# A change to a kernel

A Trainium2 kernel in Tile. Each change is traced through the code before it is run; then its result is given, and at the end why.

## The reference

~~~python
import numpy as np
import jax
import jax.numpy as jnp
def _softmax(x, axis=-1):
    return jax.nn.softmax(x, axis=axis)
def _gelu(x):
    return jax.nn.gelu(x, approximate=True)
def _silu(x):
    return jax.nn.silu(x)
def _sigmoid(x):
    return jax.nn.sigmoid(x)
def _layernorm(x, axis=-1, eps=1e-05):
    m = jnp.mean(x, axis=axis, keepdims=True)
    v = jnp.var(x, axis=axis, keepdims=True)
    return (x - m) / jnp.sqrt(v + eps)
def _scatter_add(tgt, idx, src, axis=0):
    return tgt.at[idx].add(src)
def _segment_sum(src, seg, n):
    return jax.ops.segment_sum(src, seg, n)
kernel_name = 'mk_gnn_preln_d1_gnn_r8_e85c33'
def setup_inputs(seed: int=0):
    np.random.seed(seed)
    _w = jnp.asarray
    def _rec_inputs():
        import jax
        import jax.numpy as jnp
        _gk = jax.random.key(seed)
        x = -6.415e-05 + 1 * jax.random.normal(jax.random.fold_in(_gk, 1), (1250, 1024), jnp.float32)
        src = jax.random.randint(jax.random.fold_in(_gk, 2), (20000,), 0, 1250, jnp.int32)
        dst = jax.random.randint(jax.random.fold_in(_gk, 3), (20000,), 0, 1250, jnp.int32)
        _o = jnp.argsort(dst, stable=True)
        src = src[_o]
        dst = dst[_o]
        edge_type_8 = jax.random.randint(jax.random.fold_in(_gk, 12), (20000,), 0, 8, jnp.int32)
        return (x, src, dst, edge_type_8)
    x, src, dst, edge_type_8 = _rec_inputs()
    def _L0_gnn_setup():
        import jax, jax.numpy as jnp
        import numpy as np
        N, D, R, E = (1250, 1024, 8, 10000)
        def _rgcn(x, edge_index, edge_type, weight, root, bias):
            src, dst = (edge_index[0], edge_index[1])
            msgs = x[src]
            out = x @ root + bias
            n = x.shape[0]
            for r in range(weight.shape[0]):
                mask = (edge_type == r).astype(x.dtype)
                sums = jax.ops.segment_sum(msgs * mask[:, None], dst, num_segments=n)
                cnt = jax.ops.segment_sum(mask, dst, num_segments=n)
                mean = sums / jnp.maximum(cnt, 1.0)[:, None]
                out = out + mean @ weight[r]
            return out
        key = jax.random.key(seed)
        ks = jax.random.split(key, 8)
        s = 1.0 / np.sqrt(D)
        x = jax.random.normal(ks[0], (N, D), dtype=jnp.float32)
        edge_index = jax.random.randint(ks[1], (2, E), 0, N, dtype=jnp.int64)
        edge_type = jax.random.randint(ks[2], (E,), 0, R, dtype=jnp.int64)
        weight = jax.random.normal(ks[3], (R, D, D), dtype=jnp.float32) * s
        root = jax.random.normal(ks[4], (D, D), dtype=jnp.float32) * s
        bias = jnp.zeros((D,), dtype=jnp.float32)
        w_gate = jax.random.normal(ks[5], (2 * D, D), dtype=jnp.float32) * (1.0 / np.sqrt(2 * D))
        b_gate = jnp.zeros((D,), dtype=jnp.float32)
        return {'x': x, 'edge_index': edge_index, 'edge_type': edge_type, 'weight': weight, 'root': root, 'bias': bias, 'w_gate': w_gate, 'b_gate': b_gate}
    _L0_gnn_all = _L0_gnn_setup()
    _L0_gnn_in = {k: v for k, v in _L0_gnn_all.items() if k in ('weight', 'root', 'bias', 'w_gate', 'b_gate')}
    del _L0_gnn_all
    return {'x': x, 'src': src, 'dst': dst, 'edge_type_8': edge_type_8, 'L0_gnn_weight': _L0_gnn_in['weight'], 'L0_gnn_root': _L0_gnn_in['root'], 'L0_gnn_bias': _L0_gnn_in['bias'], 'L0_gnn_w_gate': _L0_gnn_in['w_gate'], 'L0_gnn_b_gate': _L0_gnn_in['b_gate']}
def reference(x, src, dst, edge_type_8, L0_gnn_weight, L0_gnn_root, L0_gnn_bias, L0_gnn_w_gate, L0_gnn_b_gate):
    import jax
    import jax.numpy as jnp
    def _L0_gnn_ref(x, edge_index, edge_type, weight, root, bias, w_gate, b_gate):
        import jax, jax.numpy as jnp
        import numpy as np
        N, D, R, E = (1250, 1024, 8, 10000)
        def _rgcn(x, edge_index, edge_type, weight, root, bias):
            src, dst = (edge_index[0], edge_index[1])
            msgs = x[src]
            out = x @ root + bias
            n = x.shape[0]
            for r in range(weight.shape[0]):
                mask = (edge_type == r).astype(x.dtype)
                sums = jax.ops.segment_sum(msgs * mask[:, None], dst, num_segments=n)
                cnt = jax.ops.segment_sum(mask, dst, num_segments=n)
                mean = sums / jnp.maximum(cnt, 1.0)[:, None]
                out = out + mean @ weight[r]
            return out
        u = _rgcn(x, edge_index, edge_type, weight, root, bias)
        z = jnp.concatenate([u, x], axis=1) @ w_gate + b_gate
        h = jnp.tanh(u) * z + x * (1.0 - z)
        return h
    edge_index = jnp.stack([src, dst])
    h = jnp.maximum(_layernorm(x, axis=-1), 0.0)
    x = x + _L0_gnn_ref(h, edge_index, edge_type_8, L0_gnn_weight, L0_gnn_root, L0_gnn_bias, L0_gnn_w_gate, L0_gnn_b_gate)
    return x
_drawn_inputs = setup_inputs
def setup_inputs(seed=0):
    import zlib
    import numpy as np
    out = dict(_drawn_inputs(seed))
    spreads = {'L0_gnn_bias': (0.0, 0.1), 'L0_gnn_b_gate': (0.0, 0.1)}
    factors = {}
    for name, (base, spread) in spreads.items():
        noise = np.random.default_rng([zlib.crc32(name.encode()), seed]).standard_normal(out[name].shape)
        drawn = base * np.exp(spread * noise) if base else spread * noise
        out[name] = jnp.asarray(drawn.astype(out[name].dtype))
    for name, factor in factors.items():
        out[name] = (out[name] * factor).astype(out[name].dtype)
    return out
~~~

## The kernel

This version passes the check below. Parts that the changes do not touch are left out, as marked.

~~~python
from contextlib import ExitStack
from itertools import zip_longest
import concourse.bass as bass
import concourse.tile as tile
from concourse import mybir
from concourse.masks import make_identity
from concourse._compat import with_exitstack
F32 = mybir.dt.float32
BF16 = mybir.dt.bfloat16
I32 = mybir.dt.int32
I16 = mybir.dt.int16
U16 = mybir.dt.uint16
AF = mybir.ActivationFunctionType
OP = mybir.AluOpType
# ... lines 15 to 30 left out
):
# ... lines 32 to 35 left out
    P = 128
    N, D = x.shape
    R = weight.shape[0]
    E = src.shape[0]
    KC = D // P
    KQ = KC // 2
    Q = D // 2
    H = Q // 2
    ND = -(-N // P)
    NP = ND // 2
    NCH = -(-E // P)
    EL = E - (P - 1) * NCH
    G = 2
    R0 = (0, 5, R)
    K = ((28, 14, 13, 12, 11, 10, 9, 8, 7, 6), (20, 10, 8, 7, 7, 6, 5, 5, 4, 3))
    INDEXED = 3
# ... lines 52 to 61 stand in the diff
    NHI = G * ND
    FAR = 1 << 20
    CG = 4
    WIN = 64
    BEFORE = -4000
    GOT = 5
    UB = 4
    LATE = 4
    IDLE = 12
    A11, A12, A22, S1, S2, S3, S4 = range(7)
    A21 = S3
    ORDER = (A11, A12, S2, S3, S1, S4, A22)
    no_wait = mybir.DependencyQuery.ANY_SYNC
    def nrows(d):
        return min(P, N - d * P)
    def block(d):
        return slice(d * P, d * P + nrows(d))
    const = ctx.enter_context(tc.tile_pool(name="const", bufs=1))
    keep = ctx.enter_context(tc.tile_pool(name="keep", bufs=1))
    wpool = ctx.enter_context(tc.tile_pool(name="wpool", bufs=1))
    rows = ctx.enter_context(tc.tile_pool(name="rows", bufs=4))
    dram = ctx.enter_context(tc.tile_pool(name="dram", bufs=1, space=bass.MemoryType.DRAM))
    psum = ctx.enter_context(tc.tile_pool(name="psum", bufs=1, space=bass.MemoryType.PSUM))
    h_dram = dram.tile([N, D], F32, name="h_dram")
    u_dram = [dram.tile([N, D], F32, name=f"u_dram{g}") for g in range(G - 1)]
# ... lines 87 to 93 stand in the diff
    table_more = dram.tile([G * KEYS * MORE, 1], I32, name="table_more")
    edges_dram = dram.tile([3, P, NCH], F32, name="edges_dram")
    lefts_dram = dram.tile([7, P, KQ * Q], F32, name="lefts_dram")
    val_dram = dram.tile([G, KEYS], F32, name="val_dram")
    node_dram = [dram.tile([KEYS, 1], I32, name=f"node_dram{g}") for g in range(G)]
    def bank():
        return psum.tile([P, 512], F32, name="ps", bufs=4)
    def touch(b):
        of = ident.bitcast(BF16)[:, :P]
# ... lines 103 to 109 left out
    class Factors:
        def __init__(self, w, old=None):
            self.w, self.old = w, old
        def load(self, i, j, to, queue=None, k=slice(0, KQ)):
# ... lines 114 to 117 left out
        def load_first(self, k=slice(0, KQ)):
# ... lines 119 to 129 left out
            self.of = {A11: p["b11"], A12: p["b21"], S4: p["b22"], S1: p["t1"], S2: p["t2"],
                       S3: p["t3"], A22: p["t4"]}
# ... lines 132 to 224 left out
        def add(p, a, b, fresh=False, last=True):
# ... lines 226 to 350 left out
        t = [rows.tile([P, D], F32, name="row") for _ in range(4)]
# ... lines 352 to 361 left out
        for _ in range(len(stores) if n is None else n):
# ... lines 363 to 400 left out
    def transposed(aop, part, of, n, relu=False, home=None):
        for half, to in enumerate(((A11, A12), (A21, A22))[part]):
# ... lines 403 to 424 left out
        of = of.bitcast(U16).rearrange("p (h a k r) -> p h a k r", h=2, a=2, r=P)
        for a, to in enumerate(((A11, A12), (A21, A22))[part]):
# ... lines 427 to 431 left out
    def left(aop, parts=range(4)):
# ... lines 433 to 437 left out
    def product(aop, w, to, between=lambda j: None, last=None, pieces=1, second=None, third=None,
# ... lines 439 to 442 left out
        def add(b, i, fresh=False, at=slice(0, Q), ks=range(KQ)):
# ... lines 444 to 508 left out
        elif pieces == 1:
            add(b, A22)
            if last:
                last(b, 0)
            else:
                nc.scalar.copy(c21, b)
        else:
            for j in reversed(range(pieces)):
                at = slice(j * Q // pieces, (j + 1) * Q // pieces)
                b = bank()
                add(b, A22, True, at)
                last(b[:, at], at.start, d[:, at])
        if not lone:
            done()
    mats = [weight[r] for r in range(R)] + [root, w_gate[D:, :], w_gate[:D, :]]
    ROOT = R
    NM = len(mats)
    fac = [Factors(w) for w in mats]
    at_call = [0, 0, 0]
    def step(s, i, between=lambda j: None, second=None):
        if s > 0:
            kind(matrix_of(s), i, between)
            return
        t = [rows.tile([P, D], F32, name="row") for _ in range(2)]
        def beside(j):
            at_call[:] = 0, i, j
            m = matrix_of(1)
            to = {(2, 3): "a", (3, 3): "c", (NP - 1, 2): "b", (NP - 1, 3): "d"}.get((i, j))
            if to:
                m.load(to)
            if (i, j) == (NP - 1, 4):
                inner_sums(m, 0, 0)
            between(j)
        product(h_op[i], fac[s], t, between=beside, second=second, lone=i == NP - 1)
        for part in range(2):
            put(s, i, part, None, t[part])
    steps = iter([(0, i) for i in range(NP)] +
                 [(s, n) for s in range(1, NM - 1) for n in range(7)])
# ... lines 547 to 549 left out
    for _ in range(IDLE - 1):
# ... lines 551 to 553 left out
    node = const.tile([P, G, ND], I32, name="node")
    node_key = const.tile([P, G, ND], I32, name="node_key")
    idx = const.tile([P, G, ND, SLOTS], I32, name="idx")
    rcp = const.tile([P, ND, R], F32, name="rcp")
    w_of = const.tile([P, G, ND, SLOTS], F32, name="w_of")
    most = const.tile([P, 3], F32, name="most")
    ids = const.tile([P, ND], I32, name="ids")
    pos_i = const.tile([P, G, ND], I32, name="pos_i")
    n_pass = const.tile([1, 1], I32, name="n_pass")
    n_over = const.tile([1, 1], I32, name="n_over")
    n_any = const.tile([1, 1], I32, name="n_any")
    n_far = const.tile([1, 1], I32, name="n_far")
    apart = const.tile([P, 1], F32, name="apart")
    h_all = keep.tile([P, NP, 7, KQ, P], F32, name="h_all")
    h_op = [h_all[:, i] for i in range(NP)]
    def rows_of(to, of, at, op=OP.bypass):
# ... lines 570 to 575 stand in the diff
            out=of, out_offset=bass.IndirectOffsetOnAxis(ap=at, axis=0), in_=frm, in_offset=None)
        tc.declare_no_dep(ins.ins, query=no_wait, group=group, reason="rows differ")
        tc.add_to_no_dep_group(group, ins.ins)
    def slot_rows(g, of, to):
        for d in range(ND):
            rows_of(to[:, d, :], of, node_key[:, g, d:d + 1])
    def slot_weights(g, at, w, t, drc):
        n = at.shape[2]
        for r in range(R0[g], R0[g + 1]):
            by, to = rcp[:, :, r], w
            if r > R0[g]:
                by, to = drc, t
                nc.vector.tensor_sub(drc, rcp[:, :, r], rcp[:, :, r - 1])
            nc.vector.scalar_tensor_tensor(to, at, float((r - R0[g]) * N),
                                           by[:, :, None].to_broadcast([P, ND, n]),
                                           op0=OP.is_ge, op1=OP.mult)
            if r > R0[g]:
                nc.vector.tensor_add(w, w, t)
                yield
        nc.vector.scalar_tensor_tensor(w, at, float(FAR), w, op0=OP.is_lt, op1=OP.mult)
    def slot_counts(g, at, t, cum, to):
        n = R0[g + 1] - R0[g]
        nc.vector.memset(cum[:, :, 0:1], float(at.shape[2]))
        for r in range(1, n + 1):
            nc.vector.tensor_single_scalar(t, at, float(r * N), op=OP.is_ge)
            nc.vector.reduce_sum(cum[:, :, r:r + 1], t, axis=AX.X)
            yield
        nc.vector.tensor_sub(to[:, :, R0[g]:R0[g + 1]], cum[:, :, :n], cum[:, :, 1:n + 1])
    table_rows = table.rearrange("(k s) o -> k (s o)", s=SLOTS)
    more_rows = table_more.rearrange("(k s) o -> k (s o)", s=MORE)
    def rows_and_weights(g):
        for d in range(ND):
            ins = nc.gpsimd.indirect_dma_start(
                out=node_dram[g][:, :],
                out_offset=bass.IndirectOffsetOnAxis(ap=pos_i[:, g, d:d + 1], axis=0),
                in_=ids[:, d:d + 1], in_offset=None,
# ... lines 612 to 617 stand in the diff
        nc.gpsimd.dma_start(node[:, g, :], node_dram[g].rearrange("(d p) o -> p (d o)", p=P))
        yield
        yield
        nc.gpsimd.tensor_single_scalar(node_key[:, g, :], node[:, g, :], g * KEYS, op=OP.add)
        for d in range(ND):
            rows_of(idx[:, g, d, :], table_rows, node_key[:, g, d:d + 1])
# ... lines 624 to 626 left out
        of = t[:, o:o + NCH]
        return bass.AP(of.tensor, of.offset, [of.ap[0], (1, m), of.ap[1]])
    def ranks(codes, own, to, same, more, add=False):
        m = same.shape[1]
        own = own[:, None, :].to_broadcast([P, m, NCH])
        for o in range(0, WIN, m):
            nc.vector.tensor_tensor(more if o else same, sliding(codes, o, m), own,
                                    op=OP.is_equal)
            if o:
                nc.vector.tensor_add(same, same, more)
            yield
        while m > 2:
# ... lines 639 to 646 left out
    def out_of_order(codes, a, b):
        nc.vector.tensor_sub(a, codes[:, WIN:], codes[:, WIN - 1:WIN + NCH - 1])
        nc.vector.tensor_sub(b, codes[:, WIN:], codes[:, :NCH])
        nc.vector.scalar_tensor_tensor(a, a, 3.0, b, op0=OP.add, op1=OP.min)
        nc.vector.tensor_reduce(most[:, 2:3], a, axis=AX.X, op=OP.min)
        nc.vector.tensor_single_scalar(most[:, 2:3], most[:, 2:3], 1.5, op=OP.is_lt)
    def places_of(key, rank, to, t):
        nc.vector.scalar_tensor_tensor(t, key, float(SLOTS), rank, op0=OP.mult, op1=OP.add)
        nc.vector.tensor_scalar(to, rank, float(SLOTS), float(FAR), op0=OP.is_ge, op1=OP.mult)
        nc.vector.tensor_add(to, to, t)
    def to_table(row_col, at_i, c):
        ins = nc.gpsimd.indirect_dma_start(
            out=table[:, :],
            out_offset=bass.IndirectOffsetOnAxis(ap=at_i[:, c:c + 1], axis=0),
            in_=row_col[:, c:c + 1], in_offset=None,
# ... lines 662 to 669 stand in the diff
        nc.vector.tensor_single_scalar(val, runs, 2048.0, op=OP.mult)
        val3 = val.rearrange("p (g d) -> p g d", g=G)
        nc.vector.tensor_sub(val3, val3, ids_f[:, None, :].to_broadcast([P, G, ND]))
        nc.gpsimd.dma_start(val_dram.rearrange("g (p d) -> p g d", p=P), val3)
    def larger(of, val, one, junk, to):
        n = of.shape[-1]
        nc.vector.scalar_tensor_tensor(junk[:, :n], of, val, one.to_broadcast([P, n]),
                                       op0=OP.is_gt, op1=OP.mult, accum_out=to)
    room_all = keep.tile([P, 4 * H + 4 * P], F32, name="inner")
    ys_room = [room_all[:, k * Q:(k + 1) * Q] for k in range(2)]
    with ExitStack() as early:
# ... lines 681 to 683 left out
        def load_x(i, part, t=None, pieces=1):
            d = i + part * NP
            n = nrows(d)
            if t is None:
                t = xpool.tile([P, D], F32, name="xt")
            for j in range(pieces):
                at = slice(j * D // pieces, (j + 1) * D // pieces)
                (nc.scalar if j else nc.sync).dma_start(t[:n, at], x[d * P:d * P + n, at])
            return t
        def scratch(i, part):
            return h_op[i][:, 2 * part:2 * part + 2].rearrange("p a k f -> p (a k f)")
        class Normed:
            def __init__(self, d, xt, ht):
                self.d, self.n, self.xt, self.ht = d, nrows(d), xt, ht
# ... lines 698 to 704 left out
            def spread(self):
                n = self.n
                nc.vector.bn_aggr(self.mv[:n], self.st[:n].rearrange("p a b -> p (a b)"))
                nc.scalar.activation(self.sd[:n], self.mv[:n, 1:2], AF.Sqrt, bias=eps[:n])
            def scale(self):
                n = self.n
                nc.vector.reciprocal(self.rs[:n], self.sd[:n])
                nc.vector.scalar_tensor_tensor(self.less[:n], self.mv[:n, 0:1], -1.0, self.rs[:n],
                                               op0=OP.mult, op1=OP.mult)
            def centre(self, parts):
                n = self.n
                nc.vector.reciprocal(self.rs[:n], self.sd[:n])
                for j in range(parts):
                    at = slice(j * D // parts, (j + 1) * D // parts)
                    nc.vector.tensor_scalar(self.ht[:n, at], self.xt[:n, at], self.mv[:n, 0:1],
                                            self.rs[:n], op0=OP.subtract, op1=OP.mult)
            def relu(self, parts=1):
                n = self.n
                for j in range(parts):
                    at = slice(j * D // parts, (j + 1) * D // parts)
                    nc.scalar.activation(self.ht[:n, at], self.xt[:n, at], AF.Relu,
                                         scale=self.rs[:n], bias=self.less[:n])
# ... lines 727 to 750 left out
        x0.append(load_x(0, 1, pieces=2))
# ... lines 752 to 758 left out
        ix0 = first_part.enter_context(tc.tile_pool(name="ix0", bufs=1))
# ... lines 760 to 762 left out
        for name, of, pad in (("dst", dst, 2 * KEYS), ("typ", etype, R), ("src", src, 0)):
# ... lines 764 to 802 left out
        runs = ix1.tile([P, NHI], F32, name="runs")
        codes = ix1.tile([P, WIN + NCH], I16, name="codes")
        def columns():
            for _ in range(3):
                yield
            late = ix0.tile([P, NCH], F32, name="late")
# ... lines 809 to 822 left out
            row = ix0.tile([P, NCH], F32, name="row")
# ... lines 824 to 834 left out
            same, more = [ix0.tile([P, WIN // 4, NCH], BF16, name=name) for name in ("same", "more")]
# ... lines 836 to 853 left out
        def order():
            with tc.tile_pool(name="sort", bufs=1) as sp:
# ... lines 856 to 894 left out
        def norms():
# ... lines 896 to 957 left out
            for part in range(2):
# ... lines 959 to 970 left out
                next(turn_of)
                yield HEAVY
            b4[1].with_x()
            next(turn_of)
            yield
            next(turn_of)
            yield
            left(h_op[4])
# ... lines 979 to 983 left out
        def norms_and_index():
            later = index()
            for heavy in norms():
                if not heavy:
                    next(later)
# ... lines 989 to 992 left out
        while going[0]:
            s, i = next(steps)
            def on(j):
                if going[0]:
                    going[0] = next(todo, 0) is None
            step(s, i, on, second_block if (s, i) == (0, 0) else None)
    with ExitStack() as edges_part:
        gpool = edges_part.enter_context(tc.tile_pool(name="gpool", bufs=GOT))
        upool = edges_part.enter_context(tc.tile_pool(name="upool", bufs=UB))
        small = edges_part.enter_context(tc.tile_pool(name="small", bufs=1))
        drc = small.tile([P, ND], F32, name="drc")
        fresh = [GOT]
        def got():
            t = gpool.tile([P, D], F32, name="got")
            if fresh[0]:
                nc.vector.memset(t, 0.0)
                fresh[0] -= 1
            return t
        def weights(g):
            t_w = got()[:, :ND * SLOTS].rearrange("p (d k) -> p d k", k=SLOTS)
            yield from slot_weights(g, idx[:, g], w_of[:, g], t_w, drc)
        def counts(g):
            t = got()
            yield from slot_counts(
                g, idx[:, g], t[:, :ND * SLOTS].rearrange("p (d k) -> p d k", k=SLOTS),
# ... lines 1018 to 1021 left out
        def add_slot(u, g, d, k, at, w):
            n = nrows(d)
            t = got()
            nc.gpsimd.indirect_dma_start(
                out=t[:n], out_offset=None, in_=y[g][:, :],
                in_offset=bass.IndirectOffsetOnAxis(ap=at[:n, d, k:k + 1], axis=0),
                bounds_check=y[g].shape[0] - 1, oob_is_err=False)
# ... lines 1029 to 1065 stand in the diff
            def to(d, u):
                n = nrows(d)
# ... lines 1068 to 1087 stand in the diff
            for g in range(G):
                for d in range(ND):
                    if K[g][d] < SLOTS:
                        nc.vector.reduce_max(far_k[:, g * ND + d:g * ND + d + 1],
                                             w_of[:, g, d, K[g][d]:], axis=AX.X)
            nc.vector.reduce_max(most[:, 1:2], far_k, axis=AX.X)
            for _ in range(30):
                yield
            while at_call[1:] != [6, 2]:
# ... lines 1097 to 1099 left out
            nc.vector.tensor_single_scalar(beyond, beyond, 0.0, op=OP.is_gt)
# ... lines 1101 to 1103 left out
        def largest(*pairs):
            p = sum_bank("ps_q")
            for k, (of, to) in enumerate(pairs):
                nc.tensor.transpose(p[:1, k * P:(k + 1) * P], of, ident)
            for k, (of, to) in enumerate(pairs):
                nc.vector.reduce_max(to, p[:1, k * P:(k + 1) * P], axis=AX.X)
        def whole(of, to, add, least):
            nc.vector.tensor_scalar(of, of, float(add), float(least), op0=OP.add, op1=OP.max)
            nc.vector.tensor_copy(to, of)
        def passes_over(*more):
            top = const.tile([1, 1], F32, name="top")
            largest((most[:, 0:1], top), *more)
            whole(top, n_over, MORE - SLOTS, 0.0)
            nc.vector.tensor_single_scalar(n_over, n_over, 2, op=OP.arith_shift_right)
        def any_over():
            bad = const.tile([1, 1], F32, name="bad")
# ... lines 1120 to 1130 stand in the diff
            step(s, i)
            s, i = next(steps)
        def beside_group():
            yield
            while at_call[2] != 2:
                yield
            any_over()
            yield
            for g in range(G):
# ... lines 1140 to 1142 left out
        def weights_of_groups():
            as_reciprocals()
            yield
            for g in range(G):
# ... lines 1147 to 1149 left out
        class Passes:
            def __init__(self):
                scratch, edges_of = got(), got()
# ... lines 1153 to 1158 left out
                for k, t in enumerate((self.key_col, row_col, self.done)):
                    nc.gpsimd.dma_start(t, edges_dram[k])
                self.row_col = row_col.bitcast(I32)
                nc.vector.tensor_single_scalar(self.done, self.done, float(-SLOTS), op=OP.add)
                self.far_more = part_of(G * ND * MORE).bitcast(I32)
# ... lines 1164 to 1167 left out
                self.w, self.t = [part_of(ND * MORE).rearrange("p (d k) -> p d k", k=MORE)
                                  for _ in range(2)]
                self.cum, self.more = [part_of(ND * n).rearrange("p (d r) -> p d r", r=n)
                                       for n in (R + 1, R)]
            def to_table(self):
                under, where, done = self.under, self.where, self.done
                nc.gpsimd.dma_start(table_more.rearrange("(p f) o -> p (f o)", p=P), self.far_more)
                nc.vector.tensor_single_scalar(under, done, 0.0, op=OP.is_lt)
                nc.vector.tensor_single_scalar(where, done, float(MORE), op=OP.is_ge)
                nc.vector.tensor_add(under, under, where)
                nc.vector.scalar_tensor_tensor(where, self.key_col, float(MORE), done,
                                               op0=OP.mult, op1=OP.add)
                nc.vector.scalar_tensor_tensor(where, under, float(FAR), where,
                                               op0=OP.mult, op1=OP.add)
                nc.vector.tensor_scalar_max(self.where_i, where, 0.0)
                for c in range(NCH):
                    nc.gpsimd.indirect_dma_start(
# ... lines 1185 to 1187 left out
                        bounds_check=G * KEYS * MORE - 1, oob_is_err=False)
            def next(self):
                nc.vector.tensor_single_scalar(self.done, self.done, float(-MORE), op=OP.add)
        def far_ranks():
            t = got()
            key, row, rank, at, tmp = [t[:, k * NCH:(k + 1) * NCH] for k in range(5)]
            win = t[:, 5 * NCH:].bitcast(I16)[:, :WIN + NCH]
            same, more = [got()[:, :4 * NCH].bitcast(BF16).rearrange("p (m c) -> p m c", c=NCH)
# ... lines 1196 to 1199 left out
            first = codes_dram[:P * NCH].rearrange("(p c) -> p c", c=NCH)
# ... lines 1201 to 1221 left out
        def order_again():
            sizes = (NHI, NHI, NHI, ND, 1, 1)
            t = got()
            runs, val, pos, ids_f, one, part = [
                t[:, sum(sizes[:k]):sum(sizes[:k + 1])] for k in range(len(sizes))]
            nc.vector.tensor_copy(ids_f, ids)
            nc.vector.memset(one, 1.0)
            in_table, is_edge = [
                got()[:, :NHI * SLOTS].rearrange("p (b s) -> p b s", s=SLOTS) for _ in range(2)]
# ... lines 1231 to 1233 left out
            v_bc, junk = got()[:, :KEYS // 2], got().bitcast(BF16)
            for g in range(G):
# ... lines 1236 to 1244 left out
                for _ in rows_and_weights(g):
                    pass
        def counts_over():
            def load(of):
                return nc.values_load(
                    of[0:1, 0:1], min_val=0, max_val=E // MORE,
                    skip_runtime_bounds_check_because="no more passes than edges")
            with tc.If(load(n_any) > 0):
                with tc.If(load(n_far) > 0):
                    far_ranks()
                    order_again()
                    for g in range(G):
                        for _ in counts(g):
# ... lines 1258 to 1260 left out
                with tc.If(over > 0):
                    p = Passes()
                    with tc.For_i(0, over, 1):
                        p.to_table()
                        for g in range(G):
                            slot_rows(g, more_rows, p.at)
                            for _ in slot_counts(g, p.at, p.t, p.cum, p.more):
                                pass
                        nc.vector.tensor_add(rcp, rcp, p.more)
                        p.next()
        ready = beside_group()
        def on(j):
            next(ready, None)
        while (s, i) != BEGIN:
            step(s, i, on)
            s, i = next(steps)
            if (s, i) == (BEGIN[0], BEGIN[1] - 1):
                for _ in ready:
                    pass
                counts_over()
                ready = weights_of_groups()
        def with_ready(e):
# ... lines 1283 to 1291 stand in the diff
                                skip_runtime_bounds_check_because="no more passes than edges")
        with tc.If(passes > 0):
            def further(g, d, ks, at, w):
                n = nrows(d)
                u = upool.tile([P, D], F32, name="u")
                rows_of(u[:n], u_dram[-1][:, :], node[:n, g, d:d + 1])
                for k in ks:
                    add_slot(u, g, d, k, at, w)
                nc.gpsimd.indirect_dma_start(
                    out=u_dram[-1][:, :],
                    out_offset=bass.IndirectOffsetOnAxis(ap=node[:n, g, d:d + 1], axis=0),
                    in_=u[:n], in_offset=None)
            for g in range(G):
                for d in range(ND):
                    if K[g][d] < SLOTS:
                        further(g, d, range(K[g][d], SLOTS), idx[:, g], w_of[:, g])
            p = Passes()
            with tc.For_i(0, passes, 1):
                p.to_table()
                for g in range(G):
                    slot_rows(g, more_rows, p.at)
                    for _ in slot_weights(g, p.at, p.w, p.t, drc):
                        pass
                    for d in range(ND):
# ... lines 1316 to 1325 stand in the diff
            rows_of(t[:n], hr_dram[:, :], node[:n, LG, d:d + 1])
            us[d] = u
            return lambda: nc.vector.tensor_add(u[:n], u[:n], t[:n])
        def place_of(what, i, part):
            o = ("z", "d").index(what)
# ... lines 1331 to 1340 stand in the diff
                n = nrows(d)
                to_rows(out, t[:n], node[:n, LG, d:d + 1], "out")
        PIECES = ((2, Q), (4, H), (4, 0))
        piece_at = small.tile([P, len(PIECES)], I32, name="piece_at")
        for k, (m, o) in enumerate(PIECES):
            nc.vector.tensor_scalar(piece_at[:, k:k + 1], node[:, LG, ND - 1:], float(m),
                                    float(o * m // D), op0=OP.mult, op1=OP.add)
        def scatter_piece(o, t):
            m = dict((o, m) for m, o in PIECES)[o]
            k = PIECES.index((m, o))
            n = nrows(ND - 1)
            to_rows(out.rearrange("n (m c) -> (n m) c", m=m), t[:n, o:o + D // m],
                    piece_at[:n, k:k + 1], "out")
        def gate_bias(i):
# ... lines 1355 to 1388 stand in the diff
                    transposed(u_op[i % 2], part, us.pop(d), n,
# ... lines 1390 to 1431 stand in the diff
                if s == LAST and (i, k) in hooks:
                    hooks[i, k]()
            step(s, i, beside_h)
            s, i = next(steps, (NM, 0))
        rest()
        store_rows()
        for i in range(NP):
            t = [rows.tile([P, D], F32, name="row") for _ in range(2)]
            def finish(part, of, c0, more=None):
                d = 2 * i + part
                n = nrows(d)
                at = slice(c0, c0 + of.shape[-1])
# ... lines 1444 to 1461 stand in the diff
                    finish(1, t[1][:, Q:], Q)
                if j == 5:
                    finish(0, t[0][:, :Q], 0)
                    outs.append((2 * i, t[0]))
                if i + 1 < NP:
                    gate_u(i + 1, j)
            def beside_last(j):
# ... lines 1469 to 1471 left out
                elif j == 3:
                    finish(0, t[0][:, :Q], 0)
                    finish(0, t[0][:, Q:], Q)
                elif j == 4:
                    finish(1, t[1][:, Q:], Q)
                    scatter_piece(Q, t[1])
                elif j == 5:
                    outs.append((2 * i, t[0]))
                    scatter_outs()
            def finish_last(of, c0, more=None):
                finish(1, of, c0, more)
                if more is not None:
                    scatter_piece(c0, t[1])
            if i < NP - 1:
                product(u_op[i % 2], fac[NM - 1], t, between=beside_u,
                        own=("ps_n", "ps_q"),
                        last=lambda *of: finish(1, *of))
                outs.append((2 * i + 1, t[1]))
            else:
                product(u_op[i % 2], fac[NM - 1], t, between=beside_last, last=finish_last,
                        own=("ps_n", "ps_q"),
                        pieces=2, second=lambda: None,
                        aside=lambda: got()[:, :Q],
                        third=lambda c: finish(0, c, Q, got()[:, :Q]))
_INS = ["x", "src", "dst", "edge_type_8", "L0_gnn_weight", "L0_gnn_root", "L0_gnn_bias",
        "L0_gnn_w_gate", "L0_gnn_b_gate"]
def kernel(**inputs):
# ... lines 1499 to 1503 left out
    for name in _INS:
        a = _np.ascontiguousarray(inputs[name])
        arrays[f"in_{name}_dram"] = a
        args.append(nc.dram_tensor(f"in_{name}_dram", a.shape, mybir.dt.from_np(a.dtype),
                                   kind="ExternalInput").ap())
    args.append(nc.dram_tensor("out_0_dram", inputs["x"].shape, F32, kind="ExternalOutput").ap())
# ... lines 1510 to 1513 left out
~~~

## The check

Each version is built for the chip and then run in the instruction-level simulator with its race detector on. The run must end, and the outputs must be finite and agree with the reference within bounds. A version can fail by a data race, a semaphore race, a deadlock, NaN or inf, wrong values, a read of memory that it has not written, or a refusal by the build. The simulator fills memory that was never written with NaN and refuses most reads of bytes that still belong to an earlier tile. Tile gives a tile its slot at its first write; tiles of one tag take their slots in the order in which the code first writes them, while other ready work may be reordered; a deadlock over slots is found when the kernel is built. The race detector takes semaphore waits and drains, with what follows from them, as order. Queue order serves between TensorE's matmuls and transposes, except in the row-tile case below; on another engine it does not order a compute instruction's write after an earlier compute instruction's read, whatever the distance. It also counts as data races, when nothing orders them, two engines on one PSUM bank and 32-partition quadrant, reads included; two matmuls from different row tiles of one tiling mode into one bank and quadrant; and two Pool instructions in which different Q7 cores both read or both write the same 16 partitions, the cores being counted from each operand's start partition. A wait on an engine's compute instruction covers its earlier compute instructions. Most reads of SBUF or PSUM bytes last written under another tensor's name are refused, padding included.

## Change 1, to the kernel above

~~~diff
--- before.py
+++ after.py
@@ -52,10 +52,12 @@
     LAST = R + 1
     CALLS = 5
     BEGIN = (5, 2)
+    CHANGE = (8, 2)
     REGULAR = ((1, 5), (1, 3, 5))
     LOADED = (3,)
     SHARE = (9, 11, 9, 11, 9, 11, 10)
-    ENDS = 5
+    GATE = 6
+    U_LATER = range(4, 9)
     SLOTS = max(max(k) for k in K)
     MORE = 4
     KEYS = ND * P
@@ -87,7 +89,6 @@
     hr_dram = dram.tile([N, D], F32, name="hr_dram")
     z_dram = dram.tile([N, D], F32, name="z_dram")
     xh_dram = dram.tile([N, D], F32, name="xh_dram")
-    last_dram = dram.tile([N, D], F32, name="last_dram")
     codes_dram = dram.tile([WIN + NCH * P], I16, name="codes_dram")
     y = [dram.tile([(R0[g + 1] - R0[g]) * N, D], F32, name=f"y{g}") for g in range(G)]
     table = dram.tile([G * KEYS * SLOTS, 1], I32, name="table")
@@ -570,6 +571,9 @@
         nc.gpsimd.indirect_dma_start(
             out=to, out_offset=None, in_=of,
             in_offset=bass.IndirectOffsetOnAxis(ap=at, axis=0), compute_op=op)
+    def rests():
+        for _ in range(3):
+            nc.gpsimd.memset(apart, 0.0)
     def to_rows(of, frm, at, group):
         nc.gpsimd.memset(apart, 0.0)
         ins = nc.gpsimd.indirect_dma_start(
@@ -612,6 +616,7 @@
                 bounds_check=KEYS - 1, oob_is_err=False)
             tc.declare_no_dep(ins.ins, query=no_wait, group="nodes", reason="places differ")
             tc.add_to_no_dep_group("nodes", ins.ins)
+            rests()
             if d % 2:
                 yield
         yield
@@ -662,8 +667,7 @@
             bounds_check=G * KEYS * SLOTS - 1, oob_is_err=False)
         tc.declare_no_dep(ins.ins, query=no_wait, group="scatter", reason="each edge has its own slot")
         tc.add_to_no_dep_group("scatter", ins.ins)
-        for _ in range(3):
-            nc.gpsimd.memset(apart, 0.0)
+        rests()
     def of_nodes(in_table, is_edge, runs, val, ids_f):
         nc.vector.tensor_single_scalar(is_edge, in_table, float(FAR), op=OP.is_lt)
         nc.vector.reduce_sum(runs, is_edge, axis=AX.X)
@@ -1029,37 +1033,38 @@
             w = w[:n, d, k:k + 1]
             nc.vector.scalar_tensor_tensor(u[:n], t[:n], w, u[:n], op0=OP.mult, op1=OP.add)
         us = {}
-        def new_u(d):
+        def new_u(d, g=0):
+            if g == G - 1 and d in U_LATER:
+                return h_op[d - U_LATER[0]][:, :2].rearrange("p a k f -> p (a k f)")
             return upool.tile([P, D], F32, name="u")
         def first_u(g, d):
             n = nrows(d)
-            u = new_u(d)
+            u = new_u(d, g)
             if g == 0:
                 nc.sync.dma_start(u[:n], bias[None, :].to_broadcast([n, D]))
             else:
                 rows_of(u[:n], u_dram[g - 1][:, :], node[:n, g, d:d + 1])
             return u
-        def edges(g, blocks, to, late=0, more={}):
-            nb = len(blocks)
-            starts = [late + sum(K[g][d] for d in blocks[:b]) for b in range(nb + 1)]
-            leaves = [starts[b + 1] - 1 + GOT for b in range(nb)]
-            reads = [max(-1, starts[b] - (9 if d in more else 5),
-                         leaves[b - UB] if b >= UB else -1) for b, d in enumerate(blocks)]
+        def edges(g, to, late=0, more={}, lag=GOT):
+            blocks = range(ND)
+            starts = [late + sum(K[g][:d]) for d in range(ND + 1)]
+            leaves = [starts[d + 1] - 1 + lag for d in blocks]
+            reads = [max(-1, starts[d] - (9 if d in more else 5),
+                         leaves[d - UB] if lag and d >= UB else -1) for d in blocks]
             u, then = {}, {}
             for t in range(-1, leaves[-1] + 4):
-                for b, d in enumerate(blocks):
-                    if starts[b] <= t < starts[b + 1]:
-                        k = t - starts[b]
-                        add_slot(u[d], g, d, k, idx[:, g], w_of[:, g])
-                for b, d in enumerate(blocks):
-                    if t == leaves[b]:
+                for d in blocks:
+                    if starts[d] <= t < starts[d + 1]:
+                        add_slot(u[d], g, d, t - starts[d], idx[:, g], w_of[:, g])
+                for d in blocks:
+                    if t == leaves[d]:
                         then[t + 3] = to(d, u[d])
                 if then.get(t):
                     then[t]()
-                for b, d in enumerate(blocks):
-                    if t == reads[b]:
+                for d in blocks:
+                    if t == reads[d]:
                         u[d] = first_u(g, d)
-                    if d in more and t == starts[b] - 4:
+                    if d in more and t == starts[d] - 4:
                         more[d](d, u[d])
                 yield
         def u_back(g):
@@ -1068,20 +1073,22 @@
                 to_rows(u_dram[g][:, :], u[:n], node[:n, g, d:d + 1], f"u{g}")
             return to
         def spread(e, total, of):
-            share = [0 if s == LAST and n > ENDS else SHARE[n] for s, n in of]
-            parts, said = CALLS * sum(share), [0, 0]
+            def share(s, n):
+                return SHARE[n] if s <= LAST else GATE
+            parts = sum(share(*a) * (CALLS if a[0] <= LAST else 7) for a in of)
+            said = [0, 0]
             def between(k):
-                s, n, _ = at_call
-                said[0] += 0 if s == LAST and n > ENDS else SHARE[n]
+                said[0] += share(*at_call[:2])
                 while said[1] < min(total, -(-total * said[0] // parts)):
                     next(e, None)
                     said[1] += 1
-                if said[0] == parts:
+                if said[0] >= parts:
                     for _ in e:
                         pass
             return between
-        def kinds(s, n, last):
-            return [(a, b) for a in range(s, last + 1) for b in range(7) if (a, b) >= (s, n)]
+        def kinds(first, end):
+            return [(a, b) for a in range(first[0], NM) for b in range(7 if a <= LAST else NP)
+                    if first <= (a, b) < end]
         def passes_needed():
             far_k = got()[:, :NHI]
             nc.vector.memset(far_k, 0.0)
@@ -1120,11 +1127,11 @@
             passes_over((most[:, 2:3], bad))
             whole(bad, n_far, 0.0, 0.0)
             nc.vector.tensor_max(n_any, n_over, n_far)
-        def beside(e, total, s, i, last):
-            between = spread(e, total, kinds(s, i, last))
-            while s <= last:
+        def beside(e, total, s, i, end):
+            between = spread(e, total, kinds((s, i), end))
+            while (s, i) != end:
                 step(s, i, between)
-                s, i = next(steps, (NM, 0))
+                s, i = next(steps)
             return s, i
         s, i = next(steps)
         while s <= INDEXED:
@@ -1283,9 +1290,9 @@
             for _ in e:
                 next(ready, None)
                 yield
-        first_group = with_ready(edges(0, range(ND), u_back(0), LATE))
+        first_group = with_ready(edges(0, u_back(0), LATE))
         next(first_group)
-        s, i = beside(first_group, sum(K[0]) + LATE + 1, s, i, R0[2] - 1)
+        s, i = beside(first_group, sum(K[0]) + LATE + 1, s, i, CHANGE)
         rest()
         store_rows()
         passes = nc.values_load(n_pass[0:1, 0:1], min_val=0, max_val=E // MORE,
@@ -1316,10 +1323,6 @@
                         further(g, d, range(MORE), p.at, p.w)
                 p.next()
         LG = G - 1
-        HELD = 4
-        def to_last(d, u):
-            n = nrows(d)
-            nc.sync.dma_start(last_dram[d * P:d * P + n, :], u[:n])
         def add_hr(d, u):
             n = nrows(d)
             t = got()
@@ -1331,10 +1334,10 @@
             if i % 2:
                 w = fac[NM - 1].spare[o].rearrange("p k n -> p (k n)")
                 return w[:, part * D:(part + 1) * D]
-            return h_op[2 * o + part][:, :2].rearrange("p a k f -> p (a k f)")
+            return h_op[2 * o + part][:, S1:S2 + 1].rearrange("p a k f -> p (a k f)")
         def pair(i):
             return [(part, 2 * i + part, nrows(2 * i + part)) for part in range(2)]
-        hs, xhs, adds, outs = {}, {}, [], []
+        xhs, outs = {}, []
         def scatter_outs():
             while outs:
                 d, t = outs.pop(0)
@@ -1355,34 +1358,46 @@
             for part, d, n in pair(i):
                 nc.sync.dma_start(place_of("z", i, part)[:n],
                                   b_gate[None, :].to_broadcast([n, D]))
+        def gate_xh(i):
+            for part, d, n in pair(i):
+                if i:
+                    rows_of(place_of("z", i, part)[:n], xh_dram[:, :], node[:n, LG, d:d + 1],
+                            OP.add)
+                else:
+                    xhs[part] = rows.tile([P, D], F32, name="row")
+                    rows_of(xhs[part][:n], xh_dram[:, :], node[:n, LG, d:d + 1])
+        def gate_z(i):
+            for part, d, n in pair(i):
+                rows_of(place_of("z", i, part)[:n], z_dram[:, :], node[:n, LG, d:d + 1], OP.add)
+        def gate_zd(i):
+            for part, d, n in pair(i):
+                zt, dt = place_of("z", i, part), place_of("d", i, part)
+                nc.vector.scalar_tensor_tensor(zt[:n], zt[:n], -1.0, dt[:n], op0=OP.mult,
+                                               op1=OP.mult)
+                if not i:
+                    nc.vector.tensor_add(zt[:n], zt[:n], xhs[part][:n])
         def gate_rows(i, j):
-            if j == 2 and i + 1 < NP:
-                gate_bias(i + 1)
-            if j == 0:
-                for part, d, n in pair(i):
-                    xhs[part] = got()
-                    rows_of(xhs[part][:n], xh_dram[:, :], node[:n, LG, d:d + 1])
-            if j == (0 if i else 3):
-                for part, d, n in pair(i):
-                    rows_of(place_of("z", i, part)[:n], z_dram[:, :], node[:n, LG, d:d + 1],
-                            OP.add)
-            elif j == (2 if i else 5):
-                for part, d, n in pair(i):
-                    zt, dt = place_of("z", i, part), place_of("d", i, part)
-                    nc.vector.tensor_mul(zt[:n], zt[:n], dt[:n])
-                    nc.vector.tensor_add(zt[:n], zt[:n], xhs[part][:n])
+            if i == 0 and j == 3:
+                gate_z(0)
+            elif i == 0 and j == 5:
+                gate_zd(0)
+            elif i and j == 0:
+                gate_xh(i)
+            if i + 1 < NP:
+                if j == 2:
+                    gate_bias(i + 1)
+                elif j == 5:
+                    gate_z(i + 1)
         class Lefts:
             def __init__(self, of):
                 self.of = of
             def __getitem__(self, at):
                 return self.of[at[1]][(at[0], *at[2:])]
-        u_op = [Lefts([h_op[NP - 1][:, k] for k in (A11, A12)] + [a[:, S2] for a in h_op]),
-                Lefts([a[:, S3] for a in h_op] + [a[:, S1] for a in h_op[:2]])]
+        u_op = [Lefts([a[:, S3] for a in h_op] + [h_op[NP - 1][:, k] for k in (S1, S2)]),
+                Lefts([a[:, S4] for a in h_op] + [a[:, A22] for a in h_op[:2]])]
         def gate_h(i):
             for part, d, n in pair(i):
-                hs[part] = got()
-                rows_of(hs[part][:n], h_dram[:, :], node[:n, LG, d:d + 1])
-                nc.scalar.activation(place_of("d", i, part)[:n], us[d][:n], AF.Tanh)
+                nc.scalar.activation(place_of("d", i, part)[:n], us[d][:n], AF.Tanh, scale=-1.0)
         def gate_turned(i, parts=range(2)):
             for part, d, n in pair(i):
                 if part in parts:
@@ -1390,42 +1405,29 @@
                                home=None if i else lambda half: sum_bank(("ps_n", "ps_q")[half]))
             if 1 in parts:
                 left(u_op[i % 2])
-        def gate_less(i):
+        def gate_d(i):
             for part, d, n in pair(i):
-                dt = place_of("d", i, part)
-                nc.vector.tensor_sub(dt[:n], dt[:n], hs[part][:n])
+                rows_of(place_of("d", i, part)[:n], h_dram[:, :], node[:n, LG, d:d + 1], OP.add)
         def gate_u(i, j):
             if j == 2:
                 gate_h(i)
             elif j == 3:
                 gate_turned(i)
-            elif j == 4:
-                gate_less(i)
-        def gate_load(i, j):
-            if j == 0:
-                for part, d, n in pair(i):
-                    u = new_u(d)
-                    nc.sync.dma_start(u[:n], last_dram[d * P:d * P + n, :])
-                    adds.append(add_hr(d, u))
-            elif j == 2:
-                while adds:
-                    adds.pop(0)()
-        def with_hr(d):
-            return 0 < d < HELD
+                gate_d(i)
+            elif j == 6:
+                gate_zd(i)
         def first_hr(d, u):
             n = nrows(d)
             rows_of(u[:n], hr_dram[:, :], node[:n, LG, d:d + 1], OP.add)
         def keep_u(d, u):
             us[d] = u
-        blocks = [*range(HELD, ND), *range(HELD)]
-        last = edges(LG, blocks, lambda d, u: (keep_u if with_hr(d) else add_hr if d < HELD
-                                               else to_last)(d, u), LATE,
-                     {d: first_hr for d in blocks if with_hr(d)})
+        last = edges(LG, lambda d, u: (add_hr if d < 2 else keep_u)(d, u), LATE,
+                     {d: first_hr for d in range(2, ND)}, 0)
         next(last)
-        between = spread(last, LATE + sum(K[LG]) + GOT + 4, kinds(s, i, LAST))
+        between = spread(last, LATE + sum(K[LG]) + 4, kinds((s, i), (NM - 1, NP - 2)))
         hooks = {(5, 0): lambda: gate_bias(0), (5, 1): lambda: gate_h(0),
                  (5, 2): lambda: gate_turned(0, (0,)), (5, 3): lambda: gate_turned(0, (1,)),
-                 (6, 4): lambda: gate_less(0)}
+                 (5, 4): lambda: gate_d(0), (6, 0): lambda: gate_xh(0)}
         while s < NM - 1:
             def beside_h(k):
                 between(k)
@@ -1444,18 +1446,18 @@
                 to = t[part][:n, at]
                 if more is None:
                     nc.vector.tensor_mul(to, of[:n], place_of("d", i, part)[:n, at])
-                    nc.vector.tensor_add(to, to, place_of("z", i, part)[:n, at])
+                    nc.vector.tensor_sub(to, place_of("z", i, part)[:n, at], to)
                 else:
                     nc.vector.tensor_mul(more[:n], of[:n], place_of("d", i, part)[:n, at])
-                    nc.vector.tensor_add(to, to, more[:n])
+                    nc.vector.tensor_sub(to, to, more[:n])
             def beside_u(j):
+                at_call[:] = NM - 1, i, j
                 if i == 0 and j == 0:
                     fac[NM - 1].make_t4()
+                between(j)
                 gate_rows(i, j)
                 if j == 1:
                     scatter_outs()
-                if i + 2 < NP:
-                    gate_load(i + 2, j)
                 if j == (3 if i else 5):
                     finish(0, t[0][:, Q:], Q)
                 if j == (4 if i else 5):
~~~

### Trace

1. The diff, in order.
- Constants: `CHANGE = (8, 2)`, `GATE = 6` and `U_LATER = range(4, 9)` arrive. `ENDS` goes.
- `last_dram` goes, with its store and its reload.
- `rests()` holds three Pool memsets of `apart`. It now also follows each node scatter.
- `new_u(d, g)`: for the last group, blocks 4..8 live in `h_op[0..4][:, :2]`, no longer in `upool`.
- `edges` runs blocks in order 0..9 and takes a `lag`. The last group passes 0.
- `spread`, `kinds` and `beside` count steps up to an end pair, gate product calls included.
- Group 0 ends at (8,2), where it ended with s = 7.
- `place_of` moves to slots S1,S2. `u_op` moves to S3, S4, A22, and S1,S2 of `h_op[4]`.
- The gate signs change: `Tanh(scale=-1)`, accumulating gathers of h, z and xh, and `tensor_sub` in `finish`.
- `hr_dram` is added by `add_hr` for d < 2 and by `first_hr` for d >= 2.

2. Shapes. D = 1024, KQ = 4, NP = 5, ND = 10. `h_op[i][:, :2]` holds 2·4·128 = 1024 fp32, one row block. `h_op[..][:, S1:S2 + 1]` is slots 3 and 4, also 1024. Blocks 4..8 have 128 rows each. Block 9 has 1250 − 1152 = 98 rows and stays in `upool`. Slots in use: u in 0,1; z and d in 3,4 of `h_op[0..3]`; `u_op[0]` in 5 of all five and 3,4 of `h_op[4]`; `u_op[1]` in 6 of all five and 2 of `h_op[0..1]`. These sets are disjoint, and each `Lefts` has seven entries.

3. Gate algebra. `gate_h` gives tanh(−u) = −tanh(u), and `gate_d` adds h, so dt = h − tanh(u). With z0 the partial gate and b the bias, `gate_zd` forms −(z0+b)·dt + xh for i = 0. For i > 0, xh is added later through `OP.add`. `finish` subtracts of·dt, so the output is xh + z·(tanh(u) − h). The sign closes. For i > 0 the order is bias at j = 2, z at j = 5, zd at j = 6, then xh at the next j = 0, before that product's `finish` at j = 3.

4. Progress of the last group. `K[1]` sums to 20+10+8+7+7+6+5+5+4+3 = 75, so total = 4+75+4 = 83. The starts are 4, 24, 34, 42, 49, 56, 62, 67, 72, 76, 79. Parts: s = 8, n = 2..6 gives 50·5 = 250; s = 9 gives 70·5 = 350; the gate gives 4·6·7 = 168; together 768. `next(last)` runs t = −1, so step t runs when ceil(83·said/768) reaches t+1.

5. Is `h_op[..][:, :2]` overwritten while still needed? Block 4 is read at t = 49−9 = 40, needing said > 370.1. At the end of (9,1) said is 250+45+55 = 350; then come 359, 368, 377. The write is traced at (9,2), call 2. `ORDER` puts A11 and A12 at kinds 0 and 1, so both are spent if kind n uses that left. The body of `kind` is left out. Blocks 5..8 come later.

6. Does block 9 deadlock over `upool`? Blocks 0..3 take the four slots. Block 9 first writes at t = 67, needing said > 619.9. After (9,6) said is 600, and gate call j = 3 makes it 624. Block 0's last readers are `gate_h(0)` and `gate_turned(0)` at (9,5), calls 1 and 2, traced earlier. The slot frees, with no cycle.

7. Places used by hooks. At (9,5) call 0 z goes into S1,S2 of `h_op[0..1]`; S2 is kind 2 and S1 is kind 4, both passed. At calls 2 and 3 `u_op[0]` fills S3 (kind 3) and S1,S2 of `h_op[4]`. `u_op[1]` is filled during gate product 0, after all kinds. All of this closes by `ORDER`.

8. When is `hr_dram` read? For d >= 2 `first_hr` runs at starts[d]−4, first t = 30, needing said > 277.6. From 250 the calls give 259, 268, 277, 286, so this is (9,0) call 3. For d < 2 `add_hr` runs at `leaves[d] = starts[d + 1] - 1 + lag` with lag 0. Block 1 is at t = 33, needing said > 305.3, in (9,1). Block 0 is at t = 23, needing said > 212.8. Calls of (8,2)..(8,5) give 5·(9+11+9+11) = 200; (8,6) call 0 gives 210 and call 1 gives 220, and 83·220/768 = 23.8, rounded up to 24. So `rows_of(t[:n], hr_dram[:, :], node[:n, LG, d:d + 1])` for block 0 is issued at (8,6), call 1.

9. Is h·root finished by then? `matrix_of` is left out, so the place of root must follow from the rest. `mats` is the eight relations, root, w_gate[D:], w_gate[:D]. The old version began group 1's gathers of `y[1]` in s = 8, so the eight relations occupy s = 0..7. Root is thus s = 8 or 9. The old block 1 added hr at t = 50 of 88: 50·650/88 = 369.3, reached at 377, (9,0) call 2. With root at s = 9 that read would have met unfinished sums. Root is therefore s = 8.

10. What is missing at (8,6), call 1? Kind 6 is A22, the last of the seven products; in `product`, A22 goes to `c21`. Its last steps for the row blocks come after the gather. `node` permutes rows, so block 0 collects nodes from anywhere, those row blocks included, and their lower-left quarter still lacks the A22 term. The old order read hr for block 0 at t = 58, well into s = 9. The new one moved it before the end of s = 8.

11. Could Tile repair this? It builds dependencies from traced order: the later update of `hr_dram` waits for the gather, not the reverse. The old bytes are thus read in an ordered way, and no race need appear. `tensor_add(u[:n], u[:n], t[:n])` then takes an incomplete sum, used by both tanh(u) and the gate product. Nothing later corrects block 0, since `first_hr` covers only d >= 2.

12. Finite or NaN? The put and store lines are left out. The sums of five row pairs must survive from kind to kind, while `rows` has four buffers, and accumulating DMAs exist on Pool. Partial sums in DRAM are the likelier form, which makes the stale read finite. If the quarter were stored only at kind 6, unwritten bytes would be read instead.

13. The other additions. `rests()` on Pool only spaces scatters of the "nodes" group. `tensor_sub` and `scalar_tensor_tensor` on SBUF operands are legal on VectorE. Accumulating gathers go through `nc.gpsimd`, which the Trainium skill's DMA page requires for accumulate. That page also warns that nothing holds the bytes between an accumulate's read and its write; here each follows its predecessor on the same tracked tile.

14. Weighing. The layout, the slot reuse and the signs close. The read of `hr_dram` for block 0 at (8,6) call 1, ahead of the rest of root's A22 products, happens on every schedule. Wrong values are forecast for nodes of block 0, with a read of unwritten memory as the lesser alternative.

Verdict before the run: it gives wrong values (chance of passing: 14 in 100).

### Result

The version produced NaN or inf.

~~~text
NonfiniteError: hr_dram_76 has 42496 nan elements, 32.421875% of the runs that the gather moves
~~~

## Trying a fix

Step 10 found it; 42496 is 83 half-rows of 512 in block 0's 128 x 1024 gather. Step 4 miscounts: `kinds` ends before (10, 3), so parts are 726; block 0 reads at (8, 6) call 0, block 2 at (9, 0) call 1, before the old version's proven call 2. Both need delay.

~~~diff
--- before.py
+++ after.py
@@ -1065,5 +1065,5 @@
                     if t == reads[d]:
                         u[d] = first_u(g, d)
-                    if d in more and t == starts[d] - 4:
+                    if d in more and t == starts[d] - 2:
                         more[d](d, u[d])
                 yield
@@ -1422,5 +1422,8 @@
         def keep_u(d, u):
             us[d] = u
-        last = edges(LG, lambda d, u: (add_hr if d < 2 else keep_u)(d, u), LATE,
+        def both_hr(d, u):
+            first_hr(0, us[0])
+            return add_hr(d, u)
+        last = edges(LG, lambda d, u: (both_hr if d == 1 else keep_u)(d, u), LATE,
                      {d: first_hr for d in range(2, ND)}, 0)
         next(last)
~~~

Blocks 0 and 1 now read `hr_dram` at t = 33, which needs said above 288.6: (9, 0) call 4. Block 2 reads at t = 32, call 3. Both follow call 2, where the old version read complete sums. Block 0 accumulates in place, so no further `got` tile is needed, and `gate_h(0)` comes much later. The remaining risk is a hidden fault, chiefly the two `rows` tiles held by `xhs` from (9, 6). Chance of passing: 77 in 100.

The patched version passed the check.

The pass confirms that the gather of `hr_dram` came too early; the patched version was not run on a chip. It cures the fault: blocks 0 and 1 gather `hr_dram` at (9, 0) call 4. "Both need delay" is not proven for block 2, since no run moved block 0 alone and the root stores are left out. Blocks 3 to 9 also give up two steps of lead before their first slots.

## Why change 1 failed

A gather sees only the stores traced before it, and `node` lets block 0 draw rows from every row block. It must therefore follow the last store of h·root. Before the change the order 4..9, 0..3 of group 1 kept the earliest read of `hr_dram` at (9,0) call 2. On a chip the early gather would take whatever DRAM held.

The trace in hindsight. Steps 8 to 10 found the early gather, but step 12 chose the wrong outcome: "Partial sums in DRAM are the likelier form, which makes the stale read finite." That came from `rows` having four buffers and accumulating DMAs existing on Pool. No printed line shows a partial sum of root being stored in `hr_dram`.

What is printed is that `hr_dram` is a fresh `dram.tile`, with no printed initial write, and that never-written memory is NaN. That made NaN the outcome to rank first once the gather was known to precede final stores. Step 11's "incomplete sum" falls with it, and step 14 repeated the error.

Step 10 also counted only the A22 quarter. At most 610 rows lie in the lower half, about 62 of 128 in a random block, so 83 half rows' worth suggests that part of another quarter, finished earlier, was not yet stored either.

With 726 parts instead of step 4's 768, the calls in steps 5, 6, 8, 10 and 14 that rest on 768 are late. Block 4's read falls at (9,1) call 4, block 9's at (9,6) call 3 and block 1's `add_hr` at (9,0) call 4. Step 9's count for the old version is right.

To carry over. When a change moves a gather from a DRAM tile earlier in a hand-spread schedule, compute the call at which it is issued and compare it with the last store of its rows. If no earlier write of those bytes is printed, expect NaN rather than a stale finite sum.
